# Panel tridiagonalisation: projections of the next column on the panel's pairs taken on VectorE with one summing matmul, and the order of the row, norm, coefficient and product matmuls

A Trainium2 kernel in raw Bass, reviewed for correctness before it was run.

## The reference

~~~python
import numpy as np
import jax
import jax.numpy as jnp
def _softmax(x, axis=-1):
    return jax.nn.softmax(x, axis=axis)
def _gelu(x):
    return jax.nn.gelu(x, approximate=True)
def _silu(x):
    return jax.nn.silu(x)
def _sigmoid(x):
    return jax.nn.sigmoid(x)
def _layernorm(x, axis=-1, eps=1e-05):
    m = jnp.mean(x, axis=axis, keepdims=True)
    v = jnp.var(x, axis=axis, keepdims=True)
    return (x - m) / jnp.sqrt(v + eps)
def _scatter_add(tgt, idx, src, axis=0):
    return tgt.at[idx].add(src)
def _segment_sum(src, seg, n):
    return jax.ops.segment_sum(src, seg, n)
kernel_name = 'mk_adj_resnorm_d4_adj_r2_e51247'
def setup_inputs(seed: int=0):
    np.random.seed(seed)
    _w = jnp.asarray
    def _rec_inputs():
        import jax
        import jax.numpy as jnp
        _gk = jax.random.key(seed)
        x = -0.000125 + 0.9999 * jax.random.normal(jax.random.fold_in(_gk, 1), (16, 512, 128), jnp.float32)
        _a = jax.random.bernoulli(jax.random.fold_in(_gk, 2), 0.03125, (512, 512))
        _a = jnp.logical_or(_a, jnp.swapaxes(_a, -1, -2))
        _a = jnp.logical_or(_a, jnp.eye(512, dtype=bool))
        _af = _a.astype(jnp.float32)
        _af = _af * jax.random.uniform(jax.random.fold_in(_gk, 3), (512, 512), jnp.float32, 0.05, 0.000488281)
        adj = _af
        return (x, adj)
    x, adj = _rec_inputs()
    def _L0_gnn_setup():
        import jax, jax.numpy as jnp
        import numpy as np
        B, T, D, H = (64, 1024, 128, 128)
        MAX_SKIP = 4
        def _lstm_last(Wih, Whh, bih, bhh, xs):
            N, _, Hd = xs.shape
            bias = bih + bhh
            def step(carry, x_t):
                h, c = carry
                g = x_t @ Wih.T + h @ Whh.T + bias
                i, f, gg, o = jnp.split(g, 4, axis=-1)
                c = jax.nn.sigmoid(f) * c + jax.nn.sigmoid(i) * jnp.tanh(gg)
                h = jax.nn.sigmoid(o) * jnp.tanh(c)
                return ((h, c), None)
            init = (jnp.zeros((N, Hd), xs.dtype), jnp.zeros((N, Hd), xs.dtype))
            (h_last, _), _ = jax.lax.scan(step, init, jnp.swapaxes(xs, 0, 1))
            return h_last
        key = jax.random.key(seed)
        ks = jax.random.split(key, 8)
        s = 0.05
        x = jax.random.normal(ks[0], (B, T, D), jnp.float32)
        adj = jax.random.uniform(ks[1], (T, T), jnp.float32) / T
        Wg0 = jax.random.normal(ks[2], (D, H), jnp.float32) * s
        bg0 = jnp.zeros((H,), jnp.float32)
        Wg1 = jax.random.normal(ks[3], (H, H), jnp.float32) * s
        bg1 = jnp.zeros((H,), jnp.float32)
        Wih = jax.random.normal(ks[4], (MAX_SKIP, 4 * H, H), jnp.float32) * s
        Whh = jax.random.normal(ks[5], (MAX_SKIP, 4 * H, H), jnp.float32) * s
        bih = jax.random.normal(ks[6], (MAX_SKIP, 4 * H), jnp.float32) * s
        bhh = jax.random.normal(ks[7], (MAX_SKIP, 4 * H), jnp.float32) * s
        return dict(x=x, adj=adj, Wg0=Wg0, bg0=bg0, Wg1=Wg1, bg1=bg1, Wih=Wih, Whh=Whh, bih=bih, bhh=bhh)
    _L0_gnn_all = _L0_gnn_setup()
    _L0_gnn_in = {k: v for k, v in _L0_gnn_all.items() if k in ('Wg0', 'bg0', 'Wg1', 'bg1', 'Wih', 'Whh', 'bih', 'bhh')}
    del _L0_gnn_all
    def _L1_gnn_setup():
        import jax, jax.numpy as jnp
        import numpy as np
        N_STEPS = 8
        SPATIAL_SCALE = 1.0
        key = jax.random.key(seed)
        ks = jax.random.split(key, 6)
        B, N, D = (32, 512, 128)
        x = jax.random.normal(ks[0], (B, N, D), dtype=jnp.float32)
        adj_mx = jax.random.uniform(ks[1], (N, N), dtype=jnp.float32) / N
        alpha_train = jnp.ones((N,), dtype=jnp.float32)
        w = jnp.eye(D, dtype=jnp.float32) + 0.01 * jax.random.normal(ks[2], (D, D), dtype=jnp.float32)
        d = jax.random.uniform(ks[3], (D,), dtype=jnp.float32)
        fc_in_w = jax.random.normal(ks[4], (D, D), dtype=jnp.float32) * (1.0 / np.sqrt(D))
        fc_in_b = jnp.zeros((D,), dtype=jnp.float32)
        return {'x': x, 'adj_mx': adj_mx, 'alpha_train': alpha_train, 'w': w, 'd': d, 'fc_in_w': fc_in_w, 'fc_in_b': fc_in_b, 'vt': 0}
    _L1_gnn_all = _L1_gnn_setup()
    _L1_gnn_in = {k: v for k, v in _L1_gnn_all.items() if k in ('alpha_train', 'w', 'd', 'fc_in_w', 'fc_in_b')}
    del _L1_gnn_all
    def _L2_gnn_setup():
        import jax, jax.numpy as jnp
        import numpy as np
        B, N, D_IN, HID, D_OUT = (64, 512, 128, 128, 128)
        key = jax.random.key(seed)
        kf, ka, kw1, kw2 = jax.random.split(key, 4)
        features = jax.random.normal(kf, (B, N, D_IN), dtype=jnp.float32)
        A = jax.random.uniform(ka, (N, N), dtype=jnp.float32)
        A = 0.5 * (A + A.T)
        lim1 = float(np.sqrt(6.0 / (D_IN + HID)))
        lim2 = float(np.sqrt(6.0 / (HID + D_OUT)))
        W1 = jax.random.uniform(kw1, (D_IN, HID), minval=-lim1, maxval=lim1, dtype=jnp.float32)
        b1 = jnp.zeros((HID,), jnp.float32)
        W2 = jax.random.uniform(kw2, (HID, D_OUT), minval=-lim2, maxval=lim2, dtype=jnp.float32)
        b2 = jnp.zeros((D_OUT,), jnp.float32)
        return {'features': features, 'A': A, 'W1': W1, 'b1': b1, 'W2': W2, 'b2': b2}
    _L2_gnn_all = _L2_gnn_setup()
    _L2_gnn_in = {k: v for k, v in _L2_gnn_all.items() if k in ('W1', 'b1', 'W2', 'b2')}
    del _L2_gnn_all
    def _L3_gnn_setup():
        import jax, jax.numpy as jnp
        import numpy as np
        BT, N, D, HEADS, E = (512, 64, 128, 4, 256)
        LRELU_SLOPE = 0.2
        EPS = 1e-08
        key = jax.random.key(seed)
        ks = jax.random.split(key, 8)
        d = D
        return {'H': jax.random.normal(ks[0], (BT, N, d), jnp.float32), 'W_lin': jax.random.normal(ks[1], (d, d), jnp.float32) / np.sqrt(d).astype(np.float32), 'W_val': jax.random.normal(ks[2], (d, d), jnp.float32) / np.sqrt(d).astype(np.float32), 'a': jax.random.normal(ks[3], (HEADS, d // HEADS), jnp.float32), 'W_out': jax.random.normal(ks[4], (d, d), jnp.float32) / np.sqrt(d).astype(np.float32), 'A0': jax.random.uniform(ks[5], (N, N), jnp.float32), 'src': jax.random.randint(ks[6], (E,), 0, N, jnp.int32), 'dst': jax.random.randint(ks[7], (E,), 0, N, jnp.int32)}
    _L3_gnn_all = _L3_gnn_setup()
    _L3_gnn_in = {k: v for k, v in _L3_gnn_all.items() if k in ('W_lin', 'W_val', 'a', 'W_out', 'src', 'dst')}
    del _L3_gnn_all
    return {'x': x, 'adj': adj, 'L0_gnn_Wg0': _L0_gnn_in['Wg0'], 'L0_gnn_bg0': _L0_gnn_in['bg0'], 'L0_gnn_Wg1': _L0_gnn_in['Wg1'], 'L0_gnn_bg1': _L0_gnn_in['bg1'], 'L0_gnn_Wih': _L0_gnn_in['Wih'], 'L0_gnn_Whh': _L0_gnn_in['Whh'], 'L0_gnn_bih': _L0_gnn_in['bih'], 'L0_gnn_bhh': _L0_gnn_in['bhh'], 'L1_gnn_alpha_train': _L1_gnn_in['alpha_train'], 'L1_gnn_w': _L1_gnn_in['w'], 'L1_gnn_d': _L1_gnn_in['d'], 'L1_gnn_fc_in_w': _L1_gnn_in['fc_in_w'], 'L1_gnn_fc_in_b': _L1_gnn_in['fc_in_b'], 'L2_gnn_W1': _L2_gnn_in['W1'], 'L2_gnn_b1': _L2_gnn_in['b1'], 'L2_gnn_W2': _L2_gnn_in['W2'], 'L2_gnn_b2': _L2_gnn_in['b2'], 'L3_gnn_W_lin': _L3_gnn_in['W_lin'], 'L3_gnn_W_val': _L3_gnn_in['W_val'], 'L3_gnn_a': _L3_gnn_in['a'], 'L3_gnn_W_out': _L3_gnn_in['W_out'], 'L3_gnn_src': _L3_gnn_in['src'], 'L3_gnn_dst': _L3_gnn_in['dst']}
def reference(x, adj, L0_gnn_Wg0, L0_gnn_bg0, L0_gnn_Wg1, L0_gnn_bg1, L0_gnn_Wih, L0_gnn_Whh, L0_gnn_bih, L0_gnn_bhh, L1_gnn_alpha_train, L1_gnn_w, L1_gnn_d, L1_gnn_fc_in_w, L1_gnn_fc_in_b, L2_gnn_W1, L2_gnn_b1, L2_gnn_W2, L2_gnn_b2, L3_gnn_W_lin, L3_gnn_W_val, L3_gnn_a, L3_gnn_W_out, L3_gnn_src, L3_gnn_dst):
    import jax
    import jax.numpy as jnp
    def _L0_gnn_ref(x, adj, Wg0, bg0, Wg1, bg1, Wih, Whh, bih, bhh):
        import jax, jax.numpy as jnp
        import numpy as np
        B, T, D, H = (64, 1024, 128, 128)
        MAX_SKIP = 4
        def _lstm_last(Wih, Whh, bih, bhh, xs):
            N, _, Hd = xs.shape
            bias = bih + bhh
            def step(carry, x_t):
                h, c = carry
                g = x_t @ Wih.T + h @ Whh.T + bias
                i, f, gg, o = jnp.split(g, 4, axis=-1)
                c = jax.nn.sigmoid(f) * c + jax.nn.sigmoid(i) * jnp.tanh(gg)
                h = jax.nn.sigmoid(o) * jnp.tanh(c)
                return ((h, c), None)
            init = (jnp.zeros((N, Hd), xs.dtype), jnp.zeros((N, Hd), xs.dtype))
            (h_last, _), _ = jax.lax.scan(step, init, jnp.swapaxes(xs, 0, 1))
            return h_last
        h = jax.nn.relu(jnp.einsum('ts,bsh->bth', adj, x @ Wg0 + bg0))
        h = jax.nn.relu(jnp.einsum('ts,bsh->bth', adj, h @ Wg1 + bg1))
        Bv, Tv, Hd = h.shape
        for p in range(1, MAX_SKIP + 1):
            nw = Tv // p
            wins = h[:, :nw * p, :].reshape(Bv * nw, p, Hd)
            last = _lstm_last(Wih[p - 1], Whh[p - 1], bih[p - 1], bhh[p - 1], wins)
            idx = jnp.arange(nw) * p + (p - 1)
            h = h.at[:, idx, :].set(last.reshape(Bv, nw, Hd))
        return h
    def _L1_gnn_ref(x, adj_mx, alpha_train, w, d, fc_in_w, fc_in_b, vt):
        import jax, jax.numpy as jnp
        import numpy as np
        N_STEPS = 8
        SPATIAL_SCALE = 1.0
        x0 = jax.lax.stop_gradient(x)
        h = jnp.einsum('bnd,ed->bne', x, fc_in_w) + fc_in_b
        alph = jax.nn.sigmoid(alpha_train)[:, None]
        d_clamped = jnp.clip(d, 0.0, 1.0)
        w_eff = w * d_clamped @ w.T
        dt = jnp.float32(SPATIAL_SCALE / N_STEPS)
        def euler_step(h, _):
            ax = jnp.einsum('nm,bmd->bnd', adj_mx, h)
            f = alph * 0.5 * (ax - h) + h @ w_eff - h + x0
            return (h + dt * f, None)
        h, _ = jax.lax.scan(euler_step, h, None, length=N_STEPS)
        return h
    def _L2_gnn_ref(features, A, W1, b1, W2, b2):
        import jax, jax.numpy as jnp
        import numpy as np
        B, N, D_IN, HID, D_OUT = (64, 512, 128, 128, 128)
        deg = jnp.sum(A, axis=0) + jnp.sum(A, axis=1) - jnp.diagonal(A)
        d_inv_sqrt = jnp.where(deg > 0, jax.lax.rsqrt(deg), 0.0)
        L = jnp.diag(deg) - A
        L_norm = d_inv_sqrt[:, None] * L * d_inv_sqrt[None, :]
        _, U = jnp.linalg.eigh(L_norm)
        agg = jnp.einsum('mn,bnd->bmd', U.T, features)
        h = jax.nn.relu(agg @ W1 + b1)
        out = h @ W2 + b2
        return jnp.einsum('nm,bmd->bnd', U, out)
    def _L3_gnn_ref(H, W_lin, W_val, a, W_out, A0, src, dst):
        import jax, jax.numpy as jnp
        import numpy as np
        BT, N, D, HEADS, E = (512, 64, 128, 4, 256)
        LRELU_SLOPE = 0.2
        EPS = 1e-08
        bt, n, d = H.shape
        h, dh = a.shape
        Xq = (H @ W_lin.T).reshape(bt, n, h, dh)
        Xv = (H @ W_val.T).reshape(bt, n, h, dh)
        Qs = Xq[:, src]
        Kt = Xq[:, dst]
        e = jnp.einsum('behd,hd->beh', jax.nn.leaky_relu(Qs + Kt, LRELU_SLOPE), a)
        e = e + jnp.log(A0[src, dst] + EPS)[None, :, None]
        e_t = e.transpose(1, 0, 2)
        m = jax.ops.segment_max(e_t, src, num_segments=n)
        ex = jnp.exp(e_t - m[src])
        denom = jax.ops.segment_sum(ex, src, num_segments=n)
        attn = ex / denom[src]
        Vt = Xv[:, dst].transpose(1, 0, 2, 3)
        Y = jax.ops.segment_sum(attn[..., None] * Vt, src, num_segments=n)
        Y = Y.transpose(1, 0, 2, 3).reshape(bt, n, d)
        return Y @ W_out.T
    x = _layernorm(x + _L0_gnn_ref(x, adj, L0_gnn_Wg0, L0_gnn_bg0, L0_gnn_Wg1, L0_gnn_bg1, L0_gnn_Wih, L0_gnn_Whh, L0_gnn_bih, L0_gnn_bhh), axis=-1)
    x = _layernorm(x + _L1_gnn_ref(x, adj, L1_gnn_alpha_train, L1_gnn_w, L1_gnn_d, L1_gnn_fc_in_w, L1_gnn_fc_in_b, 0), axis=-1)
    x = _layernorm(x + _L2_gnn_ref(x, adj, L2_gnn_W1, L2_gnn_b1, L2_gnn_W2, L2_gnn_b2), axis=-1)
    x = _layernorm(x + _L3_gnn_ref(x, L3_gnn_W_lin, L3_gnn_W_val, L3_gnn_a, L3_gnn_W_out, adj, L3_gnn_src, L3_gnn_dst), axis=-1)
    return x
_drawn_inputs = setup_inputs
def setup_inputs(seed=0):
    import zlib
    import numpy as np
    out = dict(_drawn_inputs(seed))
    spreads = {'L0_gnn_bg0': (0.0, 0.8),
     'L0_gnn_bg1': (0.0, 0.8),
     'L1_gnn_alpha_train': (1.0, 0.6),
     'L1_gnn_fc_in_b': (0.0, 0.1),
     'L2_gnn_b1': (0.0, 0.1),
     'L2_gnn_b2': (0.0, 0.1)}
    factors = {'L0_gnn_Wg0': 8.0, 'L0_gnn_Wg1': 6.73, 'L0_gnn_Wih': 3.879, 'L0_gnn_Whh': 8.0}
    for name, (base, spread) in spreads.items():
        noise = np.random.default_rng([zlib.crc32(name.encode()), seed]).standard_normal(out[name].shape)
        drawn = base * np.exp(spread * noise) if base else spread * noise
        out[name] = jnp.asarray(drawn.astype(out[name].dtype))
    for name, factor in factors.items():
        out[name] = (out[name] * factor).astype(out[name].dtype)
    return out
~~~

## The kernel before

This version passed the check below.

Parts that the change does not touch are left out, as marked.

~~~python
from contextlib import ExitStack
import concourse.bass as bass
from concourse import mybir
F32 = mybir.dt.float32
I32 = mybir.dt.int32
ALU = mybir.AluOpType
ACT = mybir.ActivationFunctionType
AX = mybir.AxisListType
ds = bass.ds
P = 128
N = 512
C = N // P
B = 16
D = 128
TINY = 1e-30
HOUSE = N - 2
class Link:
    def __init__(self, eng, sem, lag=0):
        self.eng, self.sem, self.lag, self.n = eng, sem, lag, 0
    def __call__(self, ins):
        self.n += 1
        ins.then_inc(self.sem, 1)
# ... lines 23 to 43 left out
def allocators(nc, ctx):
    def sb(name, shape, dt=F32):
        return ctx.enter_context(nc.sbuf_tensor(name, shape, dt))
    def ps(name, shape, dt=F32):
        return ctx.enter_context(nc.psum_tensor(name, shape, dt))
    def sem(name):
        return ctx.enter_context(nc.semaphore(name))
    return sb, ps, sem
def laplacian(nc, k, adj, x):
    with ExitStack() as ctx:
# ... lines 54 to 64 left out
        diag_ready = sem("diag_ready")
        row_ready = sem("row_ready")
        dve_link = sem("lap_dve_link")
        pool_link = sem("lap_pool_link")
# ... lines 69 to 75 left out
        def _(pool):
            link = Link(pool, pool_link)
            link(pool.memset(k.ones[:], 1.0))
            pool.affine_select(out=k.ident[:], in_=k.ones[:], compare_op=ALU.is_equal, fill=0.0, base=0,
                               pattern=[[-1, P]], channel_multiplier=1).then_inc(consts, 1)
            pool.iota(k.iota[:], pattern=[[1, N]], base=0, channel_multiplier=0,
                      allow_small_or_imprecise_dtypes=True).then_inc(consts, 1)
            pool.iota(k.node[:], pattern=[[P, C]], base=0, channel_multiplier=1,
                      allow_small_or_imprecise_dtypes=True).then_inc(consts, 1)
        @block.tensor
        def _(pe):
# ... lines 87 to 96 left out
            for c in range(C):
                last = pe.matmul(dinv_row[:, c * P:(c + 1) * P], k.ones[:], dsel[:, c, :], start=True, stop=True)
            last.then_inc(row_ready, 1)
        @block.scalar
        def _(act):
# ... lines 102 to 104 left out
        def _(dve):
# ... lines 106 to 108 left out
            dve.wait_ge(consts, 3)
            link(dve.tensor_reduce(rows, k.adj[:], AX.X, ALU.add))
            for c in range(C):
                link(dve.tensor_tensor(dsel[:, c, :], k.adj[:, c, c * P:(c + 1) * P], k.ident[:], ALU.mult))
            link(dve.tensor_reduce(diag, dsel[:], AX.X, ALU.add))
            for c in range(C):
                dve.wait_ge(turn_ready, c + 1)
                dve.tensor_copy(k.adj_t[:, c, :], turned[:, c % 2, :]).then_inc(turn_used, 1)
            dve.wait_ge(turn_used, C)
            link(dve.tensor_reduce(cols, k.adj_t[:], AX.X, ALU.add))
            link(dve.tensor_tensor(deg, rows, cols, ALU.add))
            link(dve.tensor_tensor(deg, deg, diag, ALU.subtract))
# ... lines 121 to 135 left out
            link(dve.tensor_scalar(inv, inv, 0.5, None, ALU.mult))
            dve.wait_ge(row_ready, 1)
            for c in range(C):
                link(dve.scalar_tensor_tensor(out=k.neg[:, c, :], in0=k.neg[:, c, :], scalar=inv[:, c:c + 1],
                                              in1=dinv_row[:], op0=ALU.mult, op1=ALU.mult))
            for c in range(C):
                here = k.neg[:, c, c * P:(c + 1) * P]
                link(dve.scalar_tensor_tensor(out=here, in0=k.ident[:], scalar=tmp[:, c:c + 1], in1=here,
                                              op0=ALU.mult, op1=ALU.add))
NB = 32
DELTA = 2.0 ** -50
def tridiagonal(nc, k):
    with ExitStack() as ctx:
        sb, ps, sem = allocators(nc, ctx)
        BF16 = mybir.dt.bfloat16
        PARTS = 3
        A = sb("A", [P, C, N])
        parts = sb("A_parts", [P, PARTS, C, N], BF16)
        rest = sb("rest", [P, C, N])
        below = sb("below", [P, C, N])
        first = sb("first", [P, C, N])
        vwv = sb("vwv", [P, C, NB + 3, 4])
        x_parts = sb("x_parts", [P, C, PARTS], BF16)
        x_rest = sb("x_rest", [P, C])
        prod = sb("prod_x", [P, C, 2 * NB])
        xx = sb("xx", [P, 2, C])
        xx_sum = sb("xx_sum", [P, 2])
        prod_e = sb("prod_e", [P, C, 2 * NB + 1])
        corr_ae = sb("corr_ae", [P, 2, C])
        v_y_ae = sb("v_y_ae", [P, 2, C, PARTS + 1])
        y = sb("y", [P, C])
        to_y = sb("to_y", [P, C])
        inv_mask = sb("inv_mask", [P, C])
        vt_half = sb("vt_half", [P, C])
        v = sb("v", [P, C])
        x_scaled = sb("x_scaled", [P, C])
        y_scaled = sb("y_scaled", [P, C])
        side = sb("side", [P, C])
        pp_sum = sb("pp_sum", [P, 2])
        sc = sb("sc", [P, 8])
        root = sb("root", [P, 1])
        tiny = sb("tiny", [P, 1])
        off_panel = sb("off_panel", [P, NB])
        tau_panel = sb("tau_panel", [P, NB])
        vw_t = sb("vw_t", [P, N])
        wv_t = sb("wv_t", [P, N])
        change = ps("change", [P, C, N])
        row_e = ps("row_e", [P, 2 * NB])
        coef = ps("coef", [P, 2 * NB])
        product = ps("product", [P, C, PARTS])
        totals = ps("totals", [P, 4])
        set_up = sem("set_up")
        dve_did = sem("tri_dve_did")
        opened = sem("panel_opened")
        norm_ready = sem("norm_ready2")
        coef_ready = sem("coef_ready")
        row_ready = sem("row_ready2")
        product_ready = sem("product_ready")
        dot_ready = sem("dot_ready")
# ... lines 195 to 207 left out
        v1, v2 = totals[:, 0:1], totals[:, 1:2]
        panels = [(p, p * NB, min(NB, HOUSE - p * NB), p * NB // P) for p in range(N // NB)]
        pos = {}
        def window(c, start, steps):
            return vwv[:, c].rearrange("p j t -> p (j t)")[:, 8 + start:8 + start + 4 * steps]
        def norm_of(n):
            return totals[:, 2:4] if n >= 3 else change[:, 0, 0:2]
        @block.gpsimd
        def _(pool):
            link = Link(pool, pool_link)
            link(pool.memset(below[:], 1.0))
            link(pool.affine_select(out=first[:], in_=below[:], compare_op=ALU.is_equal, fill=0.0, base=-1,
                                    pattern=[[P, C], [-1, N]], channel_multiplier=1))
            pool.affine_select(out=below[:], in_=below[:], compare_op=ALU.is_gt, fill=0.0, base=0,
                               pattern=[[P, C], [-1, N]], channel_multiplier=1).then_inc(set_up, 1)
            for t, value in ((k.refl, 0.0), (k.tau, 0.0), (k.off, 0.0), (tiny, TINY * 1e-6)):
                pool.memset(t[:], value).then_inc(set_up, 1)
        @block.vector
        def _(dve):
            did = [0]
            def mark(ins, *name):
                did[0] += 1
                ins.then_inc(dve_did, 1)
                pos[name] = did[0]
            def after(*name):
                dve.wait_ge(dve_did, pos[name])
            def after_all():
                dve.wait_ge(dve_did, did[0])
            dve.wait_ge(set_up, 5)
            mark(dve.memset(vwv[:], 0.0), "clear")
            mark(dve.memset(v_y_ae[:], 0.0), "clear")
            mark(dve.tensor_scalar(A[:], k.neg[:], -1.0, None, ALU.mult), "A")
            after("clear")
            mark(dve.tensor_copy(vwv[:, :, 0, 2], first[:, :, 0]), "e", 0)
            after("A")
            mark(dve.tensor_tensor(y_scaled[:], A[:, :, 0], below[:, :, 0], ALU.mult), "x masked")
            after("x masked")
            mark(dve.scalar_tensor_tensor(out=vwv[:, :, 0, 1], in0=vwv[:, :, 0, 2], scalar=DELTA, in1=y_scaled[:],
                                          op0=ALU.mult, op1=ALU.add), "x", 0)
            mark(dve.scalar_tensor_tensor(out=x_parts[:, :, 0], in0=vwv[:, :, 0, 2], scalar=DELTA, in1=y_scaled[:],
                                          op0=ALU.mult, op1=ALU.add), "x0")
            after("x0")
            mark(dve.tensor_tensor(xx[:], vwv[:, :, 0, 1:3].rearrange("p c t -> p t c"),
                                   vwv[:, :, 0, 1].unsqueeze(1).broadcast_to([P, 2, C]), ALU.mult), "xx")
            mark(dve.tensor_tensor(x_rest[:], vwv[:, :, 0, 1], x_parts[:, :, 0], ALU.subtract), "x_rest")
            mark(dve.tensor_tensor(x_parts[:, :, 1], vwv[:, :, 0, 1], x_parts[:, :, 0], ALU.subtract), "x1")
            after("x1")
            mark(dve.tensor_tensor(x_parts[:, :, 2], x_rest[:], x_parts[:, :, 1], ALU.subtract), "x2", 0)
            mark(dve.tensor_reduce(xx_sum[:], xx[:], AX.X, ALU.add), "xx", 0)
            after_all()
            dve.sem_clear(dve_did)
            did[0] = 0
            dve.nop().then_inc(opened, 1)
            def split(p, c0):
                if c0 == C - 1:
                    return
                o = c0 * P
                n_casts = sum(2 * (C - pc0) for pp, _, _, pc0 in panels if pp < p and pc0 < C - 1)
                for i, r in enumerate(range(c0, C)):
                    dve.wait_ge(cast_ready, n_casts + i + 1)
                    mark(dve.tensor_tensor(rest[:, r, o:N], A[:, r, o:N], parts[:, 0, r, o:N], ALU.subtract), "rest", p, r)
                for i, r in enumerate(range(c0, C)):
                    dve.wait_ge(cast_ready, n_casts + (C - c0) + i + 1)
                    mark(dve.tensor_tensor(parts[:, 2, r, o:N], rest[:, r, o:N], parts[:, 1, r, o:N], ALU.subtract),
                         "split", p)
            def step(j, row, c0):
                n = C - c0
                here, there = j % 2, 1 - j % 2
                x, e = vwv[:, c0:C, here, 1], vwv[:, c0:C, here, 2]
                x_next, e_next = vwv[:, c0:C, there, 1], vwv[:, c0:C, there, 2]
                s, alpha = norm_of(n)[:, 0:1], norm_of(n)[:, 1:2]
                nb, h = off_panel[:, j:j + 1], tau_panel[:, j:j + 1]
                mask = below[:, c0:C, row + 1]
                corr, ae = corr_ae[:, 0, c0:C], corr_ae[:, 1, c0:C]
                w = vwv[:, c0:C, 2 + j, 1]
                def scaled(out, by):
                    return dve.tensor_tensor(out.rearrange("p c (j t) -> p c j t", t=2), vwv[:, c0:C, 2:2 + j, 0:2],
                                             by.rearrange("p (j t) -> p j t", t=2).unsqueeze(1).broadcast_to([P, n, j, 2]),
                                             ALU.mult)
                dve.wait_ge(root_ready, row + 1)
                mark(dve.reciprocal(q, root[:]), "q")
                dve.wait_ge(column_ready, row + 1)
                mark(dve.tensor_scalar(sgn, alpha, 0.0, 0.5, ALU.is_ge, ALU.subtract), "sgn")
                after("q")
                mark(dve.scalar_tensor_tensor(out=q2, in0=q, scalar=s, in1=root[:], op0=ALU.mult, op1=ALU.add), "q2")
                if j == 0:
                    dve.wait_ge(panel_kept, row // NB)
                after("q2")
                mark(dve.tensor_tensor(nb, q2, sgn, ALU.mult), "nb")
                after("nb")
                mark(dve.scalar_tensor_tensor(out=h, in0=nb, scalar=alpha, in1=s, op0=ALU.mult, op1=ALU.add), "h")
                mark(dve.scalar_tensor_tensor(out=v[:, c0:C], in0=e, scalar=nb, in1=x, op0=ALU.mult, op1=ALU.add), "v")
                dve.wait_ge(e_ready, row + 1)
                mark(dve.reciprocal(inv_nb, nb), "inv_nb")
                after("h")
                mark(dve.reciprocal(tau, h), "tau", row)
                after("inv_nb")
                mark(dve.tensor_scalar(inv_mask[:, c0:C], mask, inv_nb, None, ALU.mult), "inv_mask")
                if j:
                    dve.wait_ge(coef_ready, row - row // NB)
                    mark(scaled(prod[:, c0:C, 0:2 * j], coef[:, 0:2 * j]), "prod")
                    after("prod")
                    mark(dve.tensor_reduce(corr, prod[:, c0:C, 0:2 * j], AX.X, ALU.add), "corr")
                else:
                    mark(dve.memset(corr, 0.0), "corr")
                after("inv_mask")
                mark(dve.scalar_tensor_tensor(out=x_scaled[:, c0:C], in0=x, scalar=tau, in1=inv_mask[:, c0:C], op0=ALU.mult,
                                              op1=ALU.mult), "x_scaled")
                if j:
                    dve.wait_ge(row_ready, row - row // NB)
                    mark(scaled(prod_e[:, c0:C, 1:1 + 2 * j], row_e[:, 0:2 * j]), "prod_e")
                    after("prod_e")
                mark(dve.tensor_reduce(ae, prod_e[:, c0:C, 0:1 + 2 * j], AX.X, ALU.add), "ae", row)
                if j == 0:
                    after("corr")
                mark(dve.tensor_tensor(to_y[:, c0:C], corr, inv_mask[:, c0:C], ALU.mult), "to_y")
                after("ae", row)
                mark(dve.scalar_tensor_tensor(out=side[:, c0:C], in0=ae, scalar=nb, in1=corr, op0=ALU.mult, op1=ALU.add), "to_side")
                after("to_y")
                mark(dve.scalar_tensor_tensor(out=to_y[:, c0:C], in0=e_next, scalar=-DELTA, in1=to_y[:, c0:C],
                                              op0=ALU.mult, op1=ALU.add), "to_y_e")
                if n > 1:
                    mark(dve.tensor_tensor(v_y_ae[:, :, c0:C, PARTS], corr_ae[:, :, c0:C],
                                           v[:, c0:C].unsqueeze(1).broadcast_to([P, 2, n]), ALU.mult), "v_corr_ae")
                    dve.wait_ge(product_ready, row + 1)
                    mark(dve.tensor_tensor(v_y_ae[:, 0, c0:C, 0:PARTS], product[:, c0:C, :],
                                           v[:, c0:C].unsqueeze(2).broadcast_to([P, n, PARTS]), ALU.mult), "v_y")
                    mark(dve.tensor_reduce(y[:, c0:C], product[:, c0:C, :], AX.X, ALU.add), "y")
                    after("v_y")
                    mark(dve.tensor_reduce(pp_sum[:], v_y_ae[:, :, c0:C, :].rearrange("p t c i -> p t (c i)"), AX.X, ALU.add),
                         "pp", row)
                else:
                    dve.wait_ge(product_ready, row + 1)
                    mark(dve.tensor_tensor(corr, product[:, c0, 0:1], corr, ALU.add), "pp", row)
                y_product = y[:, c0:C] if n > 1 else product[:, c0, 0:1]
                after("y" if n > 1 else "to_y_e")
                mark(dve.tensor_tensor(y_scaled[:, c0:C], y_product, inv_mask[:, c0:C], ALU.mult), "y_scaled")
                after("y_scaled")
                mark(dve.tensor_tensor(y_scaled[:, c0:C], y_scaled[:, c0:C], to_y[:, c0:C], ALU.add), "y_kept")
                after("y_kept")
                mark(dve.tensor_tensor(side[:, c0:C], side[:, c0:C], y_product, ALU.add), "side")
                def next_x(out):
                    return dve.scalar_tensor_tensor(out=out, in0=x_scaled[:, c0:C], scalar=v1, in1=y_scaled[:, c0:C],
                                                    op0=ALU.mult, op1=ALU.subtract)
                dve.wait_ge(dot_ready, row + 1)
                mark(next_x(x_next), "x", row + 1)
                dve.wait_ge(half_ready, row + 1)
                mark(dve.scalar_tensor_tensor(out=k2, in0=nb, scalar=v2, in1=v1, op0=ALU.mult, op1=ALU.add), "k2")
                if n >= 3:
                    after("x", row + 1)
                    mark(dve.tensor_tensor(xx[:, :, c0:C], vwv[:, c0:C, there, 1:3].rearrange("p c t -> p t c"),
                                           x_next.unsqueeze(1).broadcast_to([P, 2, n]), ALU.mult), "xx")
                after("k2")
                mark(dve.scalar_tensor_tensor(out=w, in0=vt_half[:, c0:C], scalar=k2, in1=side[:, c0:C], op0=ALU.mult,
                                              op1=ALU.subtract), "w", row)
                if n > 1:
                    mark(next_x(x_parts[:, c0:C, 0]), "x0")
                if n >= 3:
                    after("xx")
                    mark(dve.tensor_reduce(xx_sum[:], xx[:, :, c0:C], AX.X, ALU.add), "xx", row + 1)
                if n > 1:
                    after("x0")
                    mark(dve.tensor_tensor(x_parts[:, c0:C, 1], x_next, x_parts[:, c0:C, 0], ALU.subtract), "x1")
                    mark(dve.tensor_tensor(x_rest[:, c0:C], x_next, x_parts[:, c0:C, 0], ALU.subtract), "x_rest")
                    after("x_rest")
                    mark(dve.tensor_tensor(x_parts[:, c0:C, 2], x_rest[:, c0:C], x_parts[:, c0:C, 1], ALU.subtract),
                         "x2", row + 1)
            changed = 0
            for p, base, steps, c0 in panels:
                o = c0 * P
                if p == 0:
                    split(0, 0)
                for j in range(steps):
                    step(j, base + j, c0)
                dve.wait_ge(turned_ready, p + 1)
                dve.wait_ge(half_ready, base + steps)
                dve.tensor_copy(vw_t[0:4 * steps, o:N], change[0:4 * steps, 0, o:N]).then_inc(sides_ready, 1)
                after_all()
                dve.sem_clear(dve_did)
                did[0] = 0
                dve.nop().then_inc(opened, 1)
                for r in range(c0, C):
                    changed += 1
                    dve.wait_ge(change_ready, changed)
                    mark(dve.tensor_tensor(A[:, r, o:N], A[:, r, o:N], change[:, r, o:N], ALU.add), "changed", p + 1, r)
                if p + 1 < len(panels):
                    split(p + 1, panels[p + 1][3])
            after_all()
            for c in range(C):
                mark(dve.tensor_tensor(first[:, c, 0:P], A[:, c, c * P:(c + 1) * P], k.ident[:], ALU.mult), "diag")
            after("diag")
            mark(dve.tensor_scalar(first[:, 0, P:2 * P], k.ident[:], A[:, C - 1, N - 2:N - 1], None, ALU.mult), "last")
            after("last")
            dve.nop().then_inc(set_up, 1)
            dve.wait_ge(set_up, 7)
            dve.wait_ge(panel_kept, len(panels))
            mark(dve.tensor_copy(k.diag[:], change[:, 0, :]), "diag")
            mark(dve.tensor_copy(k.off[:, N - 2:N - 1], change[:, 1, P - 1:P]), "off")
            after_all()
        @block.tensor
        def _(pe):
            def norm(j, c0):
                n = C - c0
                if n >= 3:
                    pe.matmul(norm_of(n), k.ones[:], xx_sum[:], start=True, stop=True).then_inc(norm_ready, 1)
                    return
                for c in range(c0, C):
                    last = pe.matmul(norm_of(n), vwv[:, c, j % 2, 1:2].broadcast_to([P, P]), vwv[:, c, j % 2, 1:3],
                                     start=(c == c0), stop=(c == C - 1))
                last.then_inc(norm_ready, 1)
            def coefs(row, j, c0, c):
                last = pe.matmul(coef[:, 0:2 * j].rearrange("p (j t) -> p j t", t=2), vwv[:, c, j % 2, 1:2].broadcast_to([P, P]),
                                 vwv[:, c, 2:2 + j, 1:3], start=(c == c0), stop=(c == C - 1))
                if c == C - 1:
                    last.then_inc(coef_ready, 1)
            def row_of(row, j, c0):
                c = (row + 1) // P
                pe.matmul(row_e[:, 0:2 * j].rearrange("p (j t) -> p j t", t=2), vwv[:, c, j % 2, 2:3].broadcast_to([P, P]),
                          vwv[:, c, 2:2 + j, 1:3], start=True, stop=True).then_inc(row_ready, 1)
            def products(c0):
                if c0 == C - 1:
                    last = pe.matmul(product[:, c0, 0:1], A[:, c0, c0 * P:N], vwv[:, c0, x_slot, 1:2],
                                     start=True, stop=True)
                else:
                    for r in range(c0, C):
                        for c in range(c0, C):
                            for i in range(PARTS):
                                last = pe.matmul(product[:, r, 0:PARTS], parts[:, i, c, r * P:(r + 1) * P], x_parts[:, c, :],
                                                 start=(c == c0 and i == 0), stop=(c == C - 1 and i == PARTS - 1))
                last.then_inc(product_ready, 1)
            changed = 0
            pe.wait_ge(opened, 1)
            for p, base, steps, c0 in panels:
                n = C - c0
                for j in range(steps):
                    row = base + j
                    x_slot = j % 2
                    if row:
                        pe.wait_ge(e_ready, row)
                        pe.wait_ge(vt_ready, row)
                    if n <= 2:
                        if j:
                            pe.wait_ge(dve_did, pos["x", row])
                        norm(j, c0)
                        if j == 0:
                            pe.wait_ge(dve_did, pos["split", p] if n > 1 else pos["changed", p, C - 1])
                        elif n > 1:
                            pe.wait_ge(dve_did, pos["x2", row])
                        products(c0)
                    if j:
                        pe.wait_ge(dve_did, pos["w", row - 1])
                    if j and n >= 3:
                        coefs(row, j, c0, c0)
                        pe.wait_ge(dve_did, pos["xx", row])
                    if n >= 3:
                        norm(j, c0)
                    if j:
                        for c in range(c0 + (n >= 3), C):
                            coefs(row, j, c0, c)
                        row_of(row, j, c0)
                    if n >= 3:
                        pe.wait_ge(dve_did, pos["x2", row] if j else pos["split", p])
                        products(c0)
                    if n > 1:
                        pe.wait_ge(dve_did, pos["pp", row])
                        pe.matmul(totals[:, 0:2], k.ones[:], pp_sum[:], start=True, stop=True).then_inc(dot_ready, 1)
                    else:
                        pe.wait_ge(dve_did, pos["pp", row])
                        pe.matmul(totals[:, 0:2], v[:, c0:C].broadcast_to([P, P]), corr_ae[:, :, c0], start=True, stop=True)\
                            .then_inc(dot_ready, 1)
                o = c0 * P
                pe.wait_ge(vt_ready, base + steps)
                pe.wait_ge(dve_did, pos["w", base + steps - 1])
                for i in range(2):
                    for c in range(c0, C):
                        last = pe.transpose(change[0:4 * steps, i, c * P:(c + 1) * P], window(c, i, steps), k.ident[:])
                last.then_inc(turned_ready, 1)
                pe.wait_ge(sides_ready, 2 * (p + 1))
                for r in range(c0, C):
                    pe.matmul(change[:, r, o:N], vw_t[0:4 * steps, r * P:(r + 1) * P], wv_t[0:4 * steps, o:N],
                              start=True, stop=True).then_inc(change_ready, 1)
                pe.wait_ge(opened, p + 2)
            pe.wait_ge(set_up, 6)
            for c in range(C):
                pe.matmul(change[:, 0, c * P:(c + 1) * P], k.ones[:], first[:, c, 0:P], start=True, stop=True)
            pe.matmul(change[:, 1, 0:P], k.ones[:], first[:, 0, P:2 * P], start=True, stop=True).then_inc(set_up, 1)
        @block.scalar
        def _(act):
            def casts(p, c0, where):
# ... lines 497 to 499 left out
                for r in range(c0, C):
                    if p:
                        act.wait_ge(dve_did, pos["changed", p, r])
                    act.copy(parts[:, 0, r, o:N], A[:, r, o:N]).then_inc(cast_ready, 1)
                for r in range(c0, C):
                    act.wait_ge(dve_did, pos["rest", p, r])
                    act.copy(parts[:, 1, r, o:N], rest[:, r, o:N]).then_inc(cast_ready, 1)
            act.wait_ge(set_up, 5)
            act.wait_ge(opened, 1)
            for p, base, steps, c0 in panels:
                n = C - c0
                casts(p, c0, None)
                for j in range(steps):
                    row = base + j
                    if j == 0:
                        if n == 1:
                            act.wait_ge(dve_did, pos["changed", p, C - 1])
                        act.copy(prod_e[:, c0:C, 0], A[:, c0:C, row + 1]).then_inc(column_ready, 1)
                    act.wait_ge(norm_ready, row + 1)
                    act.activation(root[:], norm_of(n)[:, 0:1], ACT.Sqrt, bias=tiny[:]).then_inc(root_ready, 1)
                    act.copy(vwv[:, c0:C, 1 - j % 2, 2], first[:, c0:C, row + 1]).then_inc(e_ready, 1)
                    act.wait_ge(dve_did, pos["tau", row])
                    act.activation(vwv[:, c0:C, 2 + j, 0:3:2], v[:, c0:C].unsqueeze(2).broadcast_to([P, n, 2]), ACT.Copy,
                                   scale=tau).then_inc(vt_ready, 1)
                    act.wait_ge(vt_ready, row + 1)
                    act.activation(vt_half[:, c0:C], vwv[:, c0:C, 2 + j, 0], ACT.Copy, scale=0.5).then_inc(half_ready, 1)
                    if j + 1 < steps:
                        act.wait_ge(dve_did, pos["ae", row])
                        act.copy(prod_e[:, c0:C, 0], A[:, c0:C, row + 2]).then_inc(column_ready, 1)
                act.wait_ge(turned_ready, p + 1)
                act.copy(wv_t[0:4 * steps, c0 * P:N], change[0:4 * steps, 1, c0 * P:N]).then_inc(sides_ready, 1)
                act.activation(k.off[:, base:base + steps], off_panel[:, 0:steps], ACT.Copy, scale=-1.0)
                act.copy(k.tau[:, base:base + steps], tau_panel[:, 0:steps])
                act.copy(k.refl[:, c0:C, base:base + steps], vwv[:, c0:C, 2:2 + steps, 0])
                act.wait_ge(opened, p + 2)
                act.drain().then_inc(panel_kept, 1)
ROUNDS = 4
CUTS = 15
BLOCK = 8
SPLITS = (N // 32, N // 16, N // 8, N // 4, N // 2)
def eigenvalues(nc, k):
    L = C * CUTS
    H = N // 2
    BF16 = mybir.dt.bfloat16
    EXPONENT, TOP = 0x7F800000, 0x7F000000
    with ExitStack() as ctx:
# ... lines 546 to 550 left out
        width = sb("width", [P, 1])
        steps = sb("steps", [P, CUTS])
        cut = sb("cut", [P, C, CUTS])
        term = sb("term", [P, 2, L])
# ... lines 555 to 601 left out
        def _(pe):
# ... lines 603 to 627 left out
            for g in range(C):
                for h in range(2):
                    last = pe.matmul(all_passed[:, g:g + 1], passed[:, h, g * P:(g + 1) * P], k.ones[:, 0:1],
                                     start=(h == 0), stop=(h == 1))
            last.then_inc(all_passed_ready, 1)
# ... lines 633 to 635 left out
        def _(dve):
# ... lines 637 to 648 left out
            link(dve.tensor_tensor(span[:, 1:N], span[:, 1:N], k.work[:, 0:N - 1], ALU.add))
            link(dve.tensor_reduce(bound[:], span[:], AX.X, ALU.max))
            link(dve.tensor_scalar(bound[:], bound[:], TINY, None, ALU.add))
            link(dve.tensor_scalar(width[:], bound[:], 2.002 / (P * L + 1), None, ALU.mult))
# ... lines 653 to 665 left out
            def sweep():
# ... lines 667 to 669 left out
                for i in range(H // BLOCK // 4):
                    for turn in range(4):
                        b = turn % 2
                        for s in range(BLOCK):
# ... lines 674 to 681 left out
                            for way in range(2):
                                pair(dve.scalar_tensor_tensor(out=poly[:, b, way, s + 2, :], in0=poly[:, b, way, s, :],
                                                              scalar=off2[:, way, row:row + 1], in1=term[:, way, :],
                                                              op0=ALU.mult, op1=ALU.subtract))
                                if last and way == 0:
                                    pair(dve.tensor_tensor(size[:], size2[:, :, 0, :], size2[:, :, 1, :], ALU.max))
                                elif last:
# ... lines 689 to 740 left out
STEPS = 8
def diffusion_terms(nc, k):
    dt = 1.0 / STEPS
    from math import comb
    with ExitStack() as ctx:
# ... lines 746 to 749 left out
        W = sb("W", [P, D])
# ... lines 751 to 800 left out
        def _(pe):
            pe.wait_ge(dve_link, ready[1])
            pe.matmul(bank[:, 0, 0:D], k.sq_t[:, 0, :], scaled[:], start=True, stop=True).then_inc(pe_done, 1)
            for j in range(2, STEPS + 1):
                pe.wait_ge(dve_link, ready[j])
# ... lines 806 to 812 left out
def vectors_and_diffusion(nc, k):
    with ExitStack() as ctx:
# ... lines 815 to 841 left out
        def _(pe):
# ... lines 843 to 855 left out
            take(pe, bias_used, C)
            def step(half, i, src, last_step=False):
                for j in range(8):
                    g, nt = rows_of(half, j)
# ... lines 860 to 883 left out
        def _(act):
# ... lines 885 to 895 left out
            for half in range(2):
# ... lines 897 to 901 left out
                if half:
                    evacuate(half, 0)
                    act.wait_ge(norm_ready, 1)
                    act.activation(root[:], norm[:], ACT.Sqrt).then_inc(root_ready, 1)
                    evacuate(half, 1)
                evacuate(half, None)
        @block.vector
        def _(dve):
# ... lines 910 to 968 left out
            link(dve.tensor_tensor(gam[:], k.vec[:], k.vec[:], ALU.mult))
            dve.tensor_reduce(norm[:], gam[:], AX.X, ALU.add).then_inc(norm_ready, 1)
            dve.tensor_copy(one[:, 0:1], k.lam[:, C - 1:C]).then_inc(top_ready, 1)
            dve.wait_ge(root_ready, 1)
# ... lines 973 to 1023 left out
def back_transform(nc, k):
    LEVELS = 7
# ... lines 1026 to 1142 left out
def load(nc, k, ins):
    with ExitStack() as ctx:
# ... lines 1145 to 1171 left out
        def _(pool):
# ... lines 1173 to 1179 left out
            pool.dma_start(k.alpha[:], ins["L1_gnn_alpha_train"].rearrange("(o n) -> o n", o=1)
                           .broadcast_to([P, N])).then_inc(vec, 16)
            for i, name in enumerate(("L3_gnn_src", "L3_gnn_dst")):
                pool.dma_start(k.edge_row[:, i, :], ins[name].rearrange("(o e) -> o e", o=1)
                               .broadcast_to([P, E])).then_inc(vec, 16)
            pool.wait_ge(vec, 16 * 12)
            pool.nop().then_inc(pool_link, 1)
# ... lines 1187 to 1212 left out
def graph_conv(nc, k):
    with ExitStack() as ctx:
# ... lines 1215 to 1265 left out
        def _(dve):
# ... lines 1267 to 1271 left out
            for i in range(B + 2):
# ... lines 1273 to 1278 left out
                if 0 <= b:
# ... lines 1280 to 1282 left out
                    dve.tensor_tensor(mixed[:, b % 2, :, :], bank[2][:, b % 2, :].rearrange("p (c d) -> p c d", d=D),
                                      bias[:].unsqueeze(1).broadcast_to([P, C, D]), ALU.add).then_inc(done[2], 1)
        @block.scalar
        def _(act):
# ... lines 1287 to 1297 left out
def lstms(nc, k):
    with ExitStack() as ctx:
# ... lines 1300 to 1315 left out
        FUNCS = (ACT.Sigmoid, ACT.Sigmoid, ACT.Tanh, ACT.Sigmoid)
# ... lines 1317 to 1366 left out
        def _(dve):
# ... lines 1368 to 1370 left out
            for s, nb, nw in plan:
                n = nb * nw
                with dve.Fori(0, B // nb // 2) as i:
                    for t in range(s):
# ... lines 1375 to 1384 left out
                        for slot in range(2):
# ... lines 1386 to 1389 left out
                            else:
                                split = "p (b w) -> p b w"
                                dve.tensor_tensor(windows(s, nb, nw, i, slot, t), og.rearrange(split, w=nw),
                                                  th.rearrange(split, w=nw), ALU.mult).then_inc(state_ready[slot], 1)
                    link.restart()
def add_turned(nc, k):
# ... lines 1396 to 1416 left out
def layer_norm(nc, k, tag, out=None):
    R = C * B
# ... lines 1419 to 1489 left out
def spectral(nc, k):
    with ExitStack() as ctx:
# ... lines 1492 to 1503 left out
        def _(pe):
            pe.matmul(bank[3][:, 0, 0:D], k.ones[0:1, :], k.rows[0:1, 2, :], start=True, stop=True).then_inc(bias_sent, 1)
            for i in range(B + 2):
                if i < B:
# ... lines 1508 to 1540 left out
        def _(dve):
# ... lines 1542 to 1544 left out
            for i in range(B + 2):
# ... lines 1546 to 1551 left out
                if 0 <= b:
                    dve.wait_ge(ready[2], b + 1)
                    dve.tensor_tensor(res[:, :, b, :], bank[2][:, b % 2, :].rearrange("p (c d) -> p c d", d=D),
                                      bias[:].unsqueeze(1).broadcast_to([P, C, D]), ALU.add).then_inc(done[2], 1)
            for j in range(16):
                g, nt = j // C, j % C
# ... lines 1558 to 1569 left out
E = 256
HEADS = 4
EC = E // P
def attention(nc, k):
    DH = D // HEADS
# ... lines 1575 to 1867 left out
def kernel(**inputs):
# ... lines 1869 to 1874 left out
    for name in inputs:
        a = _np.ascontiguousarray(inputs[name])
        arrays[name + "_dram"] = a
        ins[name] = nc.dram_tensor(name + "_dram", a.shape, _mybir.dt.from_np(a.dtype), kind="ExternalInput").ap()
    out = nc.dram_tensor("out_dram", (16, 512, 128), _mybir.dt.float32, kind="ExternalOutput").ap()
# ... lines 1880 to 1883 left out
~~~

## The change

The step of the blocked Householder reduction needs the dot products of the new column x with every (w, tau·v) pair of the panel. They were accumulated on TensorE chunk by chunk. Now VectorE multiplies x by the pairs and folds the chunks at the end of the previous step, and one matmul with ones sums the partitions and broadcasts the result; the last one-chunk panels keep the direct matmul. The row matmul moves to the front, so VectorE can form `prod_e` and `ae` while it would otherwise wait, and `prod` is issued before `inv_mask`.

~~~diff
--- before.py
+++ after.py
@@ -158,8 +158,10 @@
         x_parts = sb("x_parts", [P, C, PARTS], BF16)
         x_rest = sb("x_rest", [P, C])
         prod = sb("prod_x", [P, C, 2 * NB])
         xx = sb("xx", [P, 2, C])
+        on_pairs = sb("x_on_pairs", [P, C, 2 * NB])
+        on_pairs_sum = sb("x_on_pairs_sum", [P, 2 * NB])
         xx_sum = sb("xx_sum", [P, 2])
         prod_e = sb("prod_e", [P, C, 2 * NB + 1])
         corr_ae = sb("corr_ae", [P, 2, C])
         v_y_ae = sb("v_y_ae", [P, 2, C, PARTS + 1])
@@ -269,9 +271,9 @@
                 for i, r in enumerate(range(c0, C)):
                     dve.wait_ge(cast_ready, n_casts + (C - c0) + i + 1)
                     mark(dve.tensor_tensor(parts[:, 2, r, o:N], rest[:, r, o:N], parts[:, 1, r, o:N], ALU.subtract),
                          "split", p)
-            def step(j, row, c0):
+            def step(j, row, c0, last):
                 n = C - c0
                 here, there = j % 2, 1 - j % 2
                 x, e = vwv[:, c0:C, here, 1], vwv[:, c0:C, here, 2]
                 x_next, e_next = vwv[:, c0:C, there, 1], vwv[:, c0:C, there, 2]
@@ -287,12 +289,18 @@
                 dve.wait_ge(root_ready, row + 1)
                 mark(dve.reciprocal(q, root[:]), "q")
                 dve.wait_ge(column_ready, row + 1)
                 mark(dve.tensor_scalar(sgn, alpha, 0.0, 0.5, ALU.is_ge, ALU.subtract), "sgn")
+                if j:
+                    dve.wait_ge(row_ready, row - row // NB)
+                    mark(scaled(prod_e[:, c0:C, 1:1 + 2 * j], row_e[:, 0:2 * j]), "prod_e")
                 after("q")
                 mark(dve.scalar_tensor_tensor(out=q2, in0=q, scalar=s, in1=root[:], op0=ALU.mult, op1=ALU.add), "q2")
-                if j == 0:
+                if j:
+                    after("prod_e")
+                else:
                     dve.wait_ge(panel_kept, row // NB)
+                mark(dve.tensor_reduce(ae, prod_e[:, c0:C, 0:1 + 2 * j], AX.X, ALU.add), "ae", row)
                 after("q2")
                 mark(dve.tensor_tensor(nb, q2, sgn, ALU.mult), "nb")
                 after("nb")
                 mark(dve.scalar_tensor_tensor(out=h, in0=nb, scalar=alpha, in1=s, op0=ALU.mult, op1=ALU.add), "h")
@@ -300,29 +308,23 @@
                 dve.wait_ge(e_ready, row + 1)
                 mark(dve.reciprocal(inv_nb, nb), "inv_nb")
                 after("h")
                 mark(dve.reciprocal(tau, h), "tau", row)
+                if j:
+                    dve.wait_ge(coef_ready, row - row // NB)
+                    mark(scaled(prod[:, c0:C, 0:2 * j], coef[:, 0:2 * j]), "prod")
                 after("inv_nb")
                 mark(dve.tensor_scalar(inv_mask[:, c0:C], mask, inv_nb, None, ALU.mult), "inv_mask")
                 if j:
-                    dve.wait_ge(coef_ready, row - row // NB)
-                    mark(scaled(prod[:, c0:C, 0:2 * j], coef[:, 0:2 * j]), "prod")
                     after("prod")
                     mark(dve.tensor_reduce(corr, prod[:, c0:C, 0:2 * j], AX.X, ALU.add), "corr")
                 else:
                     mark(dve.memset(corr, 0.0), "corr")
                 after("inv_mask")
                 mark(dve.scalar_tensor_tensor(out=x_scaled[:, c0:C], in0=x, scalar=tau, in1=inv_mask[:, c0:C], op0=ALU.mult,
                                               op1=ALU.mult), "x_scaled")
-                if j:
-                    dve.wait_ge(row_ready, row - row // NB)
-                    mark(scaled(prod_e[:, c0:C, 1:1 + 2 * j], row_e[:, 0:2 * j]), "prod_e")
-                    after("prod_e")
-                mark(dve.tensor_reduce(ae, prod_e[:, c0:C, 0:1 + 2 * j], AX.X, ALU.add), "ae", row)
-                if j == 0:
-                    after("corr")
+                after("corr")
                 mark(dve.tensor_tensor(to_y[:, c0:C], corr, inv_mask[:, c0:C], ALU.mult), "to_y")
-                after("ae", row)
                 mark(dve.scalar_tensor_tensor(out=side[:, c0:C], in0=ae, scalar=nb, in1=corr, op0=ALU.mult, op1=ALU.add), "to_side")
                 after("to_y")
                 mark(dve.scalar_tensor_tensor(out=to_y[:, c0:C], in0=e_next, scalar=-DELTA, in1=to_y[:, c0:C],
                                               op0=ALU.mult, op1=ALU.add), "to_y_e")
@@ -371,15 +373,22 @@
                     mark(dve.tensor_tensor(x_rest[:, c0:C], x_next, x_parts[:, c0:C, 0], ALU.subtract), "x_rest")
                     after("x_rest")
                     mark(dve.tensor_tensor(x_parts[:, c0:C, 2], x_rest[:, c0:C], x_parts[:, c0:C, 1], ALU.subtract),
                          "x2", row + 1)
+                if n > 1 and not last:
+                    mark(dve.tensor_tensor(on_pairs[:, c0:C, 0:2 * j + 2].rearrange("p c (j t) -> p c j t", t=2),
+                                           vwv[:, c0:C, 2:3 + j, 1:3],
+                                           x_next.unsqueeze(2).unsqueeze(3).broadcast_to([P, n, j + 1, 2]), ALU.mult), "on_pairs")
+                    after("on_pairs")
+                    mark(dve.tensor_reduce(on_pairs_sum[:, 0:2 * j + 2], on_pairs[:, c0:C, 0:2 * j + 2].rearrange("p c f -> p f c"),
+                                           AX.X, ALU.add), "on_pairs", row + 1)
             changed = 0
             for p, base, steps, c0 in panels:
                 o = c0 * P
                 if p == 0:
                     split(0, 0)
                 for j in range(steps):
-                    step(j, base + j, c0)
+                    step(j, base + j, c0, j == steps - 1)
                 dve.wait_ge(turned_ready, p + 1)
                 dve.wait_ge(half_ready, base + steps)
                 dve.tensor_copy(vw_t[0:4 * steps, o:N], change[0:4 * steps, 0, o:N]).then_inc(sides_ready, 1)
                 after_all()
@@ -414,13 +423,15 @@
                 for c in range(c0, C):
                     last = pe.matmul(norm_of(n), vwv[:, c, j % 2, 1:2].broadcast_to([P, P]), vwv[:, c, j % 2, 1:3],
                                      start=(c == c0), stop=(c == C - 1))
                 last.then_inc(norm_ready, 1)
-            def coefs(row, j, c0, c):
-                last = pe.matmul(coef[:, 0:2 * j].rearrange("p (j t) -> p j t", t=2), vwv[:, c, j % 2, 1:2].broadcast_to([P, P]),
-                                 vwv[:, c, 2:2 + j, 1:3], start=(c == c0), stop=(c == C - 1))
-                if c == C - 1:
-                    last.then_inc(coef_ready, 1)
+            def coefs(j, c0):
+                if c0 == C - 1:
+                    pe.matmul(coef[:, 0:2 * j].rearrange("p (j t) -> p j t", t=2), vwv[:, c0, j % 2, 1:2].broadcast_to([P, P]),
+                              vwv[:, c0, 2:2 + j, 1:3], start=True, stop=True).then_inc(coef_ready, 1)
+                else:
+                    pe.matmul(coef[:, 0:2 * j], k.ones[:], on_pairs_sum[:, 0:2 * j], start=True, stop=True)\
+                        .then_inc(coef_ready, 1)
             def row_of(row, j, c0):
                 c = (row + 1) // P
                 pe.matmul(row_e[:, 0:2 * j].rearrange("p (j t) -> p j t", t=2), vwv[:, c, j % 2, 2:3].broadcast_to([P, P]),
                           vwv[:, c, 2:2 + j, 1:3], start=True, stop=True).then_inc(row_ready, 1)
@@ -448,27 +459,27 @@
                     if n <= 2:
                         if j:
                             pe.wait_ge(dve_did, pos["x", row])
                         norm(j, c0)
-                        if j == 0:
-                            pe.wait_ge(dve_did, pos["split", p] if n > 1 else pos["changed", p, C - 1])
-                        elif n > 1:
-                            pe.wait_ge(dve_did, pos["x2", row])
-                        products(c0)
                     if j:
                         pe.wait_ge(dve_did, pos["w", row - 1])
-                    if j and n >= 3:
-                        coefs(row, j, c0, c0)
-                        pe.wait_ge(dve_did, pos["xx", row])
-                    if n >= 3:
-                        norm(j, c0)
-                    if j:
-                        for c in range(c0 + (n >= 3), C):
-                            coefs(row, j, c0, c)
                         row_of(row, j, c0)
                     if n >= 3:
-                        pe.wait_ge(dve_did, pos["x2", row] if j else pos["split", p])
-                        products(c0)
+                        if j:
+                            pe.wait_ge(dve_did, pos["xx", row])
+                        norm(j, c0)
+                        if j:
+                            pe.wait_ge(dve_did, pos["on_pairs", row])
+                            coefs(j, c0)
+                    if j == 0:
+                        pe.wait_ge(dve_did, pos["split", p] if n > 1 else pos["changed", p, C - 1])
+                    elif n > 1:
+                        pe.wait_ge(dve_did, pos["x2", row])
+                    products(c0)
+                    if j and n <= 2:
+                        if n == 2:
+                            pe.wait_ge(dve_did, pos["on_pairs", row])
+                        coefs(j, c0)
                     if n > 1:
                         pe.wait_ge(dve_did, pos["pp", row])
                         pe.matmul(totals[:, 0:2], k.ones[:], pp_sum[:], start=True, stop=True).then_inc(dot_ready, 1)
                     else:
~~~

## The check

The check is the build for the chip, then a run in the instruction-level simulator with its race detector on. The run must end, and the outputs must be finite and agree with the reference within bounds. The ways it can end:

A. it passes
B. a data race: two accesses to the same memory (SBUF, PSUM or DRAM) that nothing orders, a PSUM bank conflict among them
C. a semaphore race: a wait that different increments can meet, or an increment or clear that is not ordered with a wait and can change what the wait sees
D. deadlock or hang: instructions wait on each other for ever, whether the build finds the cycle, the simulator stops, or the run times out
E. NaN or inf turns up in an output or on the way
F. wrong values: finite, but they differ from the reference by more than the check allows
G. a read of memory that was never written or still holds another tile's data, or an access out of bounds
H. the build refuses the kernel: no space, an operand or instruction that the hardware rules do not allow, or a check of the builder such as low-precision accumulation
I. the chip stops the program with an error

## The review, before the run

**`on_pairs` inputs.** The multiply reads `vwv[:, c0:C, 2:3 + j, 1:3]`, which includes slot 2+j of the current row.
- Its w is written by VectorE under `"w", row`. `after("x0")` and `after("x_rest")` both wait for later counts, so w has landed.
- Its t=2 value is written by ScalarE. VectorE has passed `dve.wait_ge(half_ready, row + 1)`, and ScalarE issues `vt_half` only after `act.wait_ge(vt_ready, row + 1)`, so the order carries through.
- `x_next` is older than `k2`, which is waited for.

ScalarE may meanwhile write the next e, in slots 0/1 at t=2. That is disjoint from pair slots from 2 up and from `x_next` at t=1. The old code already ran such strided neighbours side by side.

**`on_pairs_sum`.** VectorE writes 2j+2 columns in step j, and TensorE reads 2(j+1) at the next row, so the widths match.
- The read waits on `pos["on_pairs", row]`. Step row-1 sets it whenever n > 1 and it is not the last step, which is exactly when row has j > 0.
- The intermediate key `("on_pairs",)` differs from `("on_pairs", row+1)`.
- The next overwrite follows `dve.wait_ge(coef_ready, row - row // NB)`. At j = 0 the last read was in the previous panel and had already been waited for.

**Counts.** `coef_ready` and `row_ready` each rise once per row with j > 0. For row = 32p + j that is 31p + j = row - p, the waited value. Both branches of `coefs` increment once. `dve_did` gains two per step, roughly 1,150 per panel. It is cleared after `turned_ready` and `half_ready`, when TensorE and ScalarE have passed all their waits of the panel.

**Deadlock.**
- n ≥ 3: TensorE waits for w, xx, on_pairs and x2, all from VectorE's previous step. VectorE then waits for root, row, coef and product in an order TensorE can supply.
- n = 2: norm, row, product, coef; each wait is on the previous step.
- n = 1: norm waits for x and row waits for w; w needs only the previous row's dot and half.

**`row_of` moved forward.** It needs e, vt and w of row-1, all waited for. Overwriting `row_e` is safe, because VectorE's `prod_e` of row-1 precedes `"w", row-1`. ScalarE's next write to the same e slot comes a full row later, after the next norm.

**`prod_e` and `ae` moved forward.** Column 0 is covered by `column_ready`, the rest by `after("prod_e")`. For n = 1, w of row-1 reaches VectorE through `row_ready`. `ae` overwrites `corr_ae[:, 1]` only after the previous `dot_ready`. ScalarE refills column 0 only after `pos["ae", row]`. `to_side` lost its wait on `ae`, but `after("corr")` waits for a later count. At j = 0, corr is the memset, also covered.

**PSUM.** In `totals`, x0 and k2 read v1 and v2 before `"xx", row+1`, on which norm waits. The earlier version already overlapped reads of `coef` and `totals` with writes of `row_e` and `product`, so those banks are distinct. The new overlaps are of the same tensors, with `row_e` now also read beside writes of `coef` and `product`. `coef` is rewritten only after w of row-1, past the old `prod`.

**Shapes and numerics.** The operands are [P, n, j+1, 2], like `scaled`. The reduction over c uses `p c f -> p f c`, and `k.ones` then sums partitions in fp32. This is the same sum in another order, with rounding of about 1e-7. Every column read was written.

**Space.** The additions take 1.25 KiB per partition.

**Least trusted place:** the `on_pairs` read of the freshly written vt, since only the `half_ready` chain orders it. Next comes rounding, because the relu after the eigenvector projection is sensitive to signs.

A 90%, B 3%, C 1%, D 1%, E 0.5%, F 2.5%, G 0.5%, H 1.3%, I 0.2%

Forecast: A

## The result

The version passed the check. It also gave the right result on a Trainium2 chip.

## Which parts matter

Each of these was run through the same check:

- the change without its part at lines 304 to 308 (from `after("inv_nb")`) of the kernel before: passed the check
- the change without its part at lines 418 to 470 (from `def coefs(row, j, c0, c):`) of the kernel before: passed the check

## Why

**The new sum reads finished operands.** `on_pairs` multiplies `vwv[:, c0:C, 2:3 + j, 1:3]` by `x_next`. Slot 2+j has two fresh writers. VectorE writes w at t=1, and `after("x_rest")` waits for a count later than `"w", row`. ScalarE writes tau·v at t=0 and t=2. VectorE has already passed `dve.wait_ge(half_ready, row + 1)`, and ScalarE issues `vt_half` only after `act.wait_ge(vt_ready, row + 1)`. Moving the multiply above the `half_ready` wait would leave that read unordered (not run).

**One buffer serves every row.** `on_pairs_sum` is read by TensorE in row r and overwritten by VectorE at the end of step r. `dve.wait_ge(coef_ready, row - row // NB)` stands between them. For row = 32p + j with j > 0, `coef_ready` and `row_ready` have each risen 31p + j = row - p times, which is the awaited number. The last row, 509, gives 494 = 15·31 + 29. The reader's wait `pos["on_pairs", row]` exists because the writer's guard `n > 1 and not last` matches the rows where TensorE asks for it. Writer and reader agree on the width: 2j+2 columns in one step, 2(j+1) in the next.

**No new cycle.** For n = 2, TensorE issues `products(c0)` before `coefs(j, c0)`, while VectorE waits for `coef_ready` before `product_ready`. TensorE's waits there, `"x2", row` and `"on_pairs", row`, are both met in VectorE's previous step, so up to `coefs` TensorE needs nothing from VectorE's current step. Forming `on_pairs` inside the step that consumes `coef` would still work only if it preceded that step's `coef_ready` wait (not run).

**The moved row matmul.** `row_of` now follows directly on `pos["w", row - 1]`. VectorE's read of `row_e` in the previous row is marked before that count, so the overwrite is safe. `norm` for n ≥ 3 and j > 0 still waits for `"xx", row`. That wait orders its read of `xx_sum`, which the reduce so marked writes. It matters too because `"x0"` reads `v1` from `totals` after `"w"`, and `norm` writes `totals[:, 2:4]`. Starting `norm` straight after the w wait would leave the read of `xx_sum` unordered and could put a TensorE write beside a VectorE read in one tensor. The Trainium skill's PSUM page lists such an access to one bank and quadrant as a collision (not run).

**Waits that travelled with moved code.** In the earlier version `after("prod_e")` came after `corr`, so for j > 0 it also covered `to_y`'s read of `corr`. That wait moved up with `prod_e`, and the change makes `after("corr")` unconditional. The same wait covers `to_side`'s read of `ae`, which is now marked earlier. Leaving `after("corr")` under `if j == 0` would have removed the wait on `corr` for j > 0 (not run).

**Numerics.** Each coefficient is still the sum over all nodes of x times a pair entry. For n > 1 VectorE forms the products and folds the chunks, then `k.ones` sums the partitions. The order of the additions differs, and so does the engine that forms and rounds the products.

**What the runs decide.** With the `prod` move left out, the check passes, so its place before `inv_mask` is not needed for correctness. With the TensorE part left out, the check also passes, so VectorE's earlier `prod_e` and `ae` are sound against the old matmul order too. In that run nothing reads `on_pairs_sum`. Its use is therefore supported by the full version, which passed and was right on the chip, and by the run without the `prod` move, which keeps the new `coefs`. No run isolates the `half_ready`, `"xx"` or `after("corr")` orderings, and the placement of the PSUM tensors in banks is not shown.

## On a chip

A simulator pass leaves open how the orderings hold under real engine timing; here a chip run also gave the right result, but it shows nothing about margin. The Trainium skill's PSUM page reports that colliding reads near the edge of an overlap can return wrong data even without an error being raised, so one correct run is not a proof. That the orderings do exist rests on the code and on the simulator's race detector, which reported nothing.

## The review in hindsight

The review was right, and the step that decided it was the pairing of each new buffer with its waits. It gave the `half_ready` chain for the freshly written pair, `dve.wait_ge(coef_ready, row - row // NB)` for the reuse of `on_pairs_sum`, and "31p + j = row - p" for the counts. Its remark that `norm` waits on `"xx", row+1` after x0 and k2 have read v1 also closed the most delicate PSUM overlap.

One place was thinner than it should be. It says "`to_side` lost its wait on `ae`, but `after("corr")` waits for a later count". It does not say that `to_y` depended on the moved `after("prod_e")` for `corr` when j > 0, and that the now unconditional `after("corr")` replaces that cover. The conclusion is unaffected.

The rounding worry it ranked second did not show up in the check or on the chip.

## What to carry to other kernels

When a block is moved, list what its wait also covered for later code; a wait on a count that one in-order compute engine raises on completion covers every earlier instruction marked on it, so a moved wait can uncover a reader that never named it. DMA counts do not in general carry over in this way. When a producer moves to another engine, check that its guard matches the consumer's row for row, and that the single buffer's reuse is behind a wait on the consumer's completion. When matmuls are reordered, recheck the last PSUM read in each bank, not just of each tensor, against the next write to that bank, because the Trainium skill's PSUM page counts any overlap of two engines in one bank and quadrant as a collision.
